# A change to a kernel

A Trainium2 kernel in raw Bass. Each change is traced through the code before it is run; then its result is given, and at the end why.

## The inputs

From the reference program:

~~~python
kernel_name = 'mk_decoder_preln_d4_seqx_r4_610c40'
~~~

The reference program's inputs, by name, type and shape:

~~~text
x: float32 [8, 256, 256]
ctx_1024: float32 [8, 256, 256]
mask_Bx1xSxS2_ik0: int32 [8, 1, 256, 256]
mask_Bx1xS2_ik0: int32 [8, 1, 256]
mask_BxS2_bk1: bool [8, 256]
L0_attn_in_proj_w: float32 [4864, 256]
L0_attn_in_proj_b: float32 [4864]
L0_attn_conv_w: float32 [2304, 4]
L0_attn_dt_bias: float32 [32]
L0_attn_A_log: float32 [32]
L0_attn_L: float32 [32, 15]
L0_attn_D: float32 [32]
L0_attn_norm_w: float32 [2048]
L0_attn_out_proj_w: float32 [256, 2048]
L0_attn_out_proj_b: float32 [256]
L0_xattn_Wq: float32 [256, 256]
L0_xattn_bq: float32 [256]
L0_xattn_Wk: float32 [256, 256]
L0_xattn_bk: float32 [256]
L0_xattn_Wv: float32 [256, 256]
L0_xattn_bv: float32 [256]
L0_xattn_Wo: float32 [256, 256]
L0_xattn_bo: float32 [256]
L0_ffn_gate_w: float32 [8, 256]
L0_ffn_gate_b: float32 [8]
L0_ffn_w1: float32 [8, 256, 256]
L0_ffn_b1: float32 [8, 256]
L0_ffn_w3: float32 [8, 256, 256]
L0_ffn_b3: float32 [8, 256]
L0_ffn_w2: float32 [8, 256, 256]
L0_ffn_b2: float32 [8, 256]
L0_ffn_ws1: float32 [512, 256]
L0_ffn_bs1: float32 [512]
L0_ffn_ws3: float32 [512, 256]
L0_ffn_bs3: float32 [512]
L0_ffn_ws2: float32 [256, 512]
L0_ffn_bs2: float32 [256]
L1_attn_Wq: float32 [256, 256]
L1_attn_Wk: float32 [256, 256]
L1_attn_Wv: float32 [256, 256]
L1_attn_Wo: float32 [256, 256]
L1_attn_bo: float32 [256]
L1_attn_w: float32 [16]
L1_attn_v: float32 [16]
L1_xattn_Wv: float32 [256, 256]
L1_xattn_Wk: float32 [256, 256]
L1_xattn_Wq: float32 [256, 256]
L1_xattn_Wo: float32 [256, 256]
L1_xattn_bo: float32 [256]
L1_ffn_w_gate: float32 [768, 256]
L1_ffn_w_up: float32 [768, 256]
L1_ffn_w_down: float32 [256, 768]
L2_attn_A: float32 [64]
L2_attn_B: float32 [64, 256]
L2_attn_C: float32 [256, 64]
L2_attn_D: float32 [256]
L2_attn_log_dt: float32 [256]
L2_ffn_switch_w: float32 [256, 8]
L2_ffn_switch_b: float32 [8]
L2_ffn_w1: float32 [8, 256, 1024]
L2_ffn_b1: float32 [8, 1024]
L2_ffn_w2: float32 [8, 1024, 256]
L2_ffn_b2: float32 [8, 256]
L3_attn_Wq: float32 [256, 256]
L3_attn_bq: float32 [256]
L3_attn_Wk: float32 [256, 256]
L3_attn_bk: float32 [256]
L3_attn_Wv: float32 [256, 256]
L3_attn_bv: float32 [256]
L3_attn_gamma: float32 [256]
L3_attn_beta: float32 [256]
L3_xattn_Wq: float32 [256, 512]
L3_xattn_Wkv: float32 [256, 1024]
L3_xattn_Wo: float32 [512, 256]
L3_xattn_ln_x_g: float32 [256]
L3_xattn_ln_x_b: float32 [256]
L3_xattn_ln_l_g: float32 [256]
L3_xattn_ln_l_b: float32 [256]
L3_xattn_ln_o_g: float32 [256]
L3_xattn_ln_o_b: float32 [256]
L3_ffn_gate_w: float32 [8, 256]
L3_ffn_we_gate: float32 [8, 256, 256]
L3_ffn_we_up: float32 [8, 256, 256]
L3_ffn_we_down: float32 [8, 256, 256]
L3_ffn_ws_gate: float32 [512, 256]
L3_ffn_ws_up: float32 [512, 256]
L3_ffn_ws_down: float32 [256, 512]
~~~

## The kernel

This version passes the check below. Parts that the changes do not touch are left out, as marked.

~~~python
from contextlib import ExitStack
import math
import numpy as np
import concourse.bass as bass
from concourse import mybir
P = 128
B, T, D = 8, 256, 256
N = B * T
NT = N // P
KD = D // P
TB = T // P
BLK = 512
# ... lines 13 to 80 left out
        nc, sig = self.nc, Signals(self.nc, tag)
# ... lines 82 to 97 left out
    sig = Signals(nc, tag)
# ... lines 99 to 118 left out
    sig = Signals(nc, tag)
# ... lines 120 to 193 left out
def routed(c, tag, top, F, gated, biases, renorm=False, capacity=None, shared=0):
    nc, w = c.nc, c.dram
    R, M, KINDS, SM = 8, F // P, 1 + gated, shared // P
    S = top * NT + R - 1
# ... lines 198 to 201 left out
    with ExitStack() as stack:
# ... lines 203 to 206 left out
        gate, gate_b = sb("gate", [P, KD, R]), sb("gate_b", [P, R])
        iota, less64 = sb("iota", [P, S]), sb("less64", [P, R])
        tri, tri16 = sb("tri", [P, 2, P]), sb("tri16", [P, 2, P], BF16)
        ones = sb("ones", [P, R])
        prob, tmp, spot = sb("prob", [P, NT, R]), sb("tmp", [P, NT, R]), sb("spot", [P, NT, R])
        onehot = [sb(f"onehot{k}", [P, NT, R]) for k in range(top)]
        taken = sb("taken", [P, NT + 1, R], BF16)
        best, wsum = sb("best", [P, top, NT]), sb("wsum", [P, NT])
        n_tiles, upto, before = sb("n_tiles", [P, R]), sb("upto", [P, R]), sb("before", [P, R])
        over, owner, owner_i = sb("over", [P, S, R]), sb("owner", [P, S]), sb("owner_i", [P, S], I32)
# ... lines 217 to 231 left out
        if biases:
            pairs += [(gate_b[:], w[f"{tag}_gate_b"].rearrange("(a n) -> a n", a=1).to_broadcast([P, R]))]
# ... lines 234 to 241 left out
        sig = Signals(nc, tag)
# ... lines 243 to 249 left out
        with nc.Block() as block:
# ... lines 251 to 253 left out
            logits = c.banks[7][:, 0:NT * R].rearrange("p (t e) -> p t e", t=NT)
            counts = c.banks[7][:, NT * R:(2 * NT + 1) * R]
# ... lines 256 to 260 left out
            counted = counts.rearrange("p (t e) -> p t e", e=R)
            @block.sync
            def _(sp):
# ... lines 264 to 271 left out
                for s in range(S):
                    e = sp.value_load(owner_i[0:1, s:s + 1], min_val=0, max_val=R - 1)
# ... lines 274 to 291 left out
            def _(pe):
# ... lines 293 to 352 left out
                for j in range(1, NT + 1):
                    last = mm(counts[:, j * R:], tri16[:, 1, :], flat[:, 0:(NT + 1 - j) * R], start=False, stop=(j == NT))
# ... lines 355 to 467 left out
            def _(dve):
# ... lines 469 to 483 left out
                bc = lambda a: a.unsqueeze(2).to_broadcast([P, NT, R])
                each = lambda a: a[:].unsqueeze(1).to_broadcast([P, NT, R])
# ... lines 486 to 488 left out
                v.tensor_scalar(less64[:], iota[:, 0:R], -64.0, None, ALU.add)
# ... lines 490 to 496 left out
                ch.link(v.tensor_reduce(best[:, 0, :], prob[:], AX.X, ALU.max))
                v.tensor_tensor(prob[:], prob[:], bc(best[:, 0, :]), ALU.subtract).then_inc(sig("centred"), 1)
                dve.wait_ge(sig("exp"), 1)
                ch.link(v.tensor_reduce(wsum[:], prob[:], AX.X, ALU.add))
                ch.link(v.reciprocal(wsum[:], wsum[:]))
                ch.link(v.tensor_tensor(prob[:], prob[:], bc(wsum[:]), ALU.mult))
                for k in range(top):
                    ch.link(v.tensor_reduce(best[:, k, :], prob[:], AX.X, ALU.max))
                    ch.link(v.tensor_tensor(tmp[:], prob[:], bc(best[:, k, :]), ALU.is_equal))
                    ch.link(v.scalar_tensor_tensor(out=tmp[:], in0=tmp[:], scalar=-64.0, in1=each(iota[:, 0:R]), op0=ALU.mult, op1=ALU.add))
                    ch.link(v.tensor_reduce(wsum[:], tmp[:], AX.X, ALU.min))
# ... lines 508 to 526 left out
                for k in range(top):
                    ch.link(v.tensor_tensor(tmp[:], onehot[k][:], spot[:], ALU.mult))
                    ch.link(v.tensor_reduce(place[:, k, :], tmp[:], AX.X, ALU.add))
                v.tensor_copy(place_i[:], place[:]).then_inc(sig("place"), 1)
                ch.link(v.tensor_tensor(over[:], upto[:].unsqueeze(1).to_broadcast([P, S, R]), iota[:].unsqueeze(2).to_broadcast([P, S, R]), ALU.is_le))
                ch.link(v.tensor_reduce(owner[:], over[:], AX.X, ALU.add))
                ch.link(v.tensor_scalar(owner[:], owner[:], float(R - 1), None, ALU.min))
                v.tensor_copy(owner_i[:], owner[:]).then_inc(sig("owner"), 1)
                if capacity:
                    ch.link(v.tensor_scalar(spot[:], counted[:, 0:NT, :], float(capacity), None, ALU.is_lt))
                    for k in range(top):
                        ch.link(v.tensor_tensor(tmp[:], onehot[k][:], spot[:], ALU.mult))
                        ch.link(v.tensor_reduce(wsum[:], tmp[:], AX.X, ALU.add))
# ... lines 540 to 622 left out
def softmax_attention(c, tag, H, rows, MQ, KT, DV, kind, scale, norm=None):
# ... lines 624 to 636 left out
    n, S = len(items), len(items[0][1])
# ... lines 638 to 654 left out
    with ExitStack() as stack:
# ... lines 656 to 751 left out
        sig = Signals(nc, tag)
        with nc.Fori(0, B // ROWS) as turn:
            with nc.Block() as block:
# ... lines 755 to 781 left out
                def _(pe):
# ... lines 783 to 826 left out
                    def scores(u):
                        r, first = divmod(u * G, n)
                        banks = []
                        for q in range(S):
                            for d in range(G):
# ... lines 832 to 834 left out
                                t, at, nk = segs[q]
                                m, mk, ps = parts(h)
                                last = nc.tensor.matmul(banks[d][:, at:at + nk], qT[r % 2][ps, m, t * P:(t + 1) * P], kT[r % 2][ps, mk, 0:nk],
# ... lines 838 to 847 left out
                    def weigh(u):
# ... lines 849 to 853 left out
                        for kt in range(KT):
                            for d in range(G):
# ... lines 856 to 858 left out
                                if twins == 2:
                                    at = 0 if causal and kt == 0 else P if causal else 0
                                    out = acc[0][rows_out, tile * T + at:(tile + 1) * T]
                                    come_from = pT[(u * G + d) % NPT][:, kt * T:(kt + 1) * T - at]
# ... lines 863 to 898 left out
                def _(act):
# ... lines 900 to 925 left out
                    def exponent(g):
# ... lines 927 to 930 left out
                        for e, (t, at, nk) in enumerate(items[i][1]):
                            nc.scalar.activation(p_sb[g % NP][:, at:at + nk], s_sb[g % NSB][:, at:at + nk], ACT.Exp,
# ... lines 933 to 964 left out
                def _(pool):
                    for r in range(ROWS):
                        for i, (h, segs) in enumerate(items):
# ... lines 968 to 972 left out
                            else:
                                for e, (t, at, nk) in enumerate(segs):
                                    one = p_sb[g % NP][:, at:at + nk]
# ... lines 976 to 978 left out
                def _(dve):
# ... lines 980 to 1027 left out
                    def maximum(g):
# ... lines 1029 to 1031 left out
                        if causal:
                            for e, (t, at, nk) in enumerate(items[i][1]):
                                last = vec.tensor_reduce(nm[:, i, e:e + 1], s[:, at:at + nk], AX.X, ALU.max, negate=True)
                        else:
                            last = vec.tensor_reduce(nm[:, i, :], s[:].rearrange("p (e s) -> p e s", e=S), AX.X, ALU.max, negate=True)
# ... lines 1037 to 1113 left out
def layer2_xattn(c):
    nc, w = c.nc, c.dram
    normalise(c, "n2x", c.x, dstT=c.xT)
    with ExitStack() as stack:
# ... lines 1118 to 1124 left out
        sig = Signals(nc, "L2x")
        with nc.Fori(0, B // ROWS) as turn:
            with nc.Block() as block:
# ... lines 1128 to 1189 left out
                def _(dve):
# ... lines 1191 to 1200 left out
                    for i, (r, t) in enumerate(items):
# ... lines 1202 to 1214 left out
                        vec.tensor_reduce(nmax[:, i:i + 1], scores[i % 3][:], AX.X, ALU.max, negate=True).then_inc(sig("max"), 1)
# ... lines 1216 to 1236 left out
def layer1_ffn(c):
    nc, w = c.nc, c.dram
    I = 768
# ... lines 1240 to 1245 left out
    with ExitStack() as stack:
# ... lines 1247 to 1259 left out
        def scale_of(ch, vec, t, factor=None):
# ... lines 1261 to 1272 left out
        def clip(ch, vec, a, low=True):
# ... lines 1274 to 1276 left out
        sig = Signals(nc, "L1f")
        with nc.Block() as block:
# ... lines 1279 to 1375 left out
            def _(dve):
                ch = Chain(dve, sig("dve_chain"))
                vec = nc.vector
                absmax = lambda o, a: vec.tensor_reduce(o, a, AX.X, ALU.max, apply_absolute_value=True)
                def dequantise(n):
                    a = nat[n].rearrange("p a b -> p (a b)").rearrange("p (g i) -> p g i", i=32)
                    wide = lambda t: t[:].unsqueeze(2).to_broadcast([P, 48, 32])
                    ch.link(vec.tensor_reduce(bs[:], a, AX.X, ALU.max, apply_absolute_value=True))
# ... lines 1384 to 1395 left out
                def of_units(which, n):
                    dve.wait_ge(sig("seen"), (which + 1) * UNITS)
                    ch.link(vec.tensor_reduce(s[n][:, 0:1], unit_max[:, which, :], AX.X, ALU.max))
# ... lines 1399 to 1436 left out
                vec.tensor_reduce(s["mix"][:, 0:1], mx[:, 0, :], AX.X, ALU.max).then_inc(sig("maxima"), 1)
# ... lines 1438 to 1455 left out
                vec.tensor_reduce(s["out"][:, 0:1], mx[:, 1, :], AX.X, ALU.max).then_inc(sig("maxima"), 1)
# ... lines 1457 to 1474 left out
def layer2_attn(c):
    nc, w = c.nc, c.dram
    L, S = 64, 64
# ... lines 1478 to 1481 left out
    with ExitStack() as stack:
# ... lines 1483 to 1486 left out
        with ExitStack() as inner:
# ... lines 1488 to 1496 left out
            with nc.Block() as block:
# ... lines 1498 to 1508 left out
                def _(dve):
# ... lines 1510 to 1517 left out
                    for k in range(KD):
                        dve.wait_ge(sig("powers"), k + 1)
                        ch.link(vec.tensor_tensor(ex[k][:], ex[k][:], cm[:, k, :].unsqueeze(1).to_broadcast([P, L, S]), ALU.mult))
                        ch.link(vec.tensor_reduce(taps[:, k, :], ex[k][:], AX.X, ALU.add))
# ... lines 1522 to 1539 left out
        both = [sb(f"both{k}", [P, B, HT]) for k in range(KD)]
# ... lines 1541 to 1543 left out
        sig = Signals(nc, "L2a")
# ... lines 1545 to 1613 left out
def layer3_attn(c):
    nc, w = c.nc, c.dram
    H, DH = 16, 16
    with ExitStack() as stack:
# ... lines 1618 to 1634 left out
        sig = Signals(nc, "L3a")
        with nc.Fori(0, B // 2) as turn:
            with nc.Block() as block:
# ... lines 1638 to 1694 left out
                def _(dve):
# ... lines 1696 to 1705 left out
                    for r in range(2):
# ... lines 1707 to 1721 left out
                        for t in range(TB):
                            last = vec.tensor_reduce(z[:, t, :], tmp[:, t, 0, :].rearrange("p (h d) -> p h d", h=H), AX.X, ALU.add)
# ... lines 1724 to 1785 left out
        sig = Signals(nc, "L0x_z")
# ... lines 1787 to 1797 left out
        sig = Signals(nc, "L0x")
# ... lines 1799 to 1934 left out
                    wide = lambda a: a[:].unsqueeze(1).to_broadcast([P, TB, D])
                    by_token = lambda bank: bank[:].rearrange("p (t d) -> p t d", t=TB)
                    flat = lambda a: a[:].rearrange("p t d -> p (t d)")
                    def raw_keys(r):
                        bank = d_ring.take(dve)
                        d_ring.empty(vec.tensor_tensor(rk[:], by_token(bank), wide(bk), ALU.add))
                        dve.wait_ge(d_ring.emptied, d_ring.n_out)
                        vec.tensor_scalar(ek[:], rk[:], 0.0, None, ALU.min).then_inc(sig("k_min"), 1)
                    def keys(r):
                        dve.wait_ge(sig("exp_k"), r + 1)
                        vec.scalar_tensor_tensor(out=flat(k[r % 2]), in0=flat(rk), scalar=0.0, in1=flat(ek),
                                                 op0=ALU.max, op1=ALU.add).then_inc(sig("k"), 1)
                    def divide(r):
                        dve.wait_ge(sig("inverse"), KD * (r + 1))
                        dve.wait_ge(sig("weighted"), STEPS * (r + 1))
                        for t in range(TB):
                            ts = slice(t * P, (t + 1) * P)
                            vec.tensor_tensor(cT[:, :, ts], acc[t][:, 0:D].rearrange("p (m t) -> p m t", m=KD), den[r % 2][:, :, ts],
                                              ALU.mult).then_inc(sig("cT"), 1)
                    def denominators(r):
                        bank, d = d_ring.take(dve), den[r % 2]
                        d_ring.empty(vec.tensor_tensor(d[:], q[r % 2][:], bank[:].rearrange("p (m t) -> p m t", m=KD), ALU.mult))
                        dve.wait_ge(d_ring.emptied, d_ring.n_out)
                        vec.tensor_scalar(d[:], d[:], 1e-6, None, ALU.add).then_inc(sig("den"), 1)
                    def invert(r, m):
                        dve.wait_ge(sig("den"), r + 1)
                        d = den[r % 2][:, m, :]
                        vec.reciprocal(d, d).then_inc(sig("inverse"), 1)
                    def add(r):
                        bank = d_ring.take(dve)
                        if r:
                            dve.wait_ge(sig("added"), r)
                        d_ring.empty(vec.tensor_tensor(y[:], by_token(bank), wide(bo), ALU.add))
                        dve.wait_ge(d_ring.emptied, d_ring.n_out)
                        xr = c.x[:, bass.ts(row_of(r), TB), :]
                        vec.tensor_tensor(xr, xr, y[:], ALU.add).then_inc(sig("added"), 1)
                    def masks(u):
                        if u >= 2:
                            dve.wait_ge(sig("weighted"), u - 1)
                        for d in range(G):
                            bank = s_ring.take(dve)
                            s_ring.empty(vec.tensor_tensor(att[(u % 2) * G + d][:], bank[:, 0:3 * P], causal[:], ALU.mult))
                    raw_keys(0)
                    keys(0)
                    for u in range(total):
                        r, gi = divmod(u, STEPS)
                        if gi == 3 and r + 1 < ROWS:
                            raw_keys(r + 1)
                        masks(u)
                        if gi == 0:
                            if r:
                                divide(r - 1)
                            denominators(r)
                        if gi in (1, 2):
                            invert(r, gi - 1)
                        if gi == 2 and r:
                            add(r - 1)
                        if gi == 3 and r + 1 < ROWS:
                            keys(r + 1)
                    divide(ROWS - 1)
                    add(ROWS - 1)
            sig.clear()
        sig.close()
def layer0_attn(c):
    nc, w = c.nc, c.dram
    H, HD, DI, KC = 32, 64, 2048, 4
    MH = H * 16 // P
    MX = 18
    NPX, NPH = MX // 2, H // 2
    PAIRS = B * NPH
# ... lines 2005 to 2013 stand in the diff
        rho, a = s // NPH + 1, s % NPH
        keys = [("XT", rho - 1, p) for p in (6, 7, 8)] if a == 0 and 1 <= rho <= B else []
        if rho < B:
            keys += [(what, rho, n) for what, n in A_AT.get(a, [])]
        if s % 2 == 1 and 0 <= s - 1 and s - 1 < PAIRS:
            keys.append(("F", s - 1, 0))
        if a == 3 and rho >= 2:
            keys.append(("SS", rho - 2, 0))
        if a % GRP == 2 and 0 <= s - 6 and s - 6 < PAIRS:
            keys.append(("O", (s - 6) // GRP, 0))
        if a % GRP == 3 and 0 <= s + 1 < PAIRS:
            keys.append(("E", s + 1, 0))
            keys += [("Z", s + 1, 0), ("Z", s + 3, 0)]
        return keys
    steps = range(FIRST, LAST)
    order = [key for s in steps for key in items_at(s)]
    index = {key: i for i, key in enumerate(order)}
    by_act = lambda key: key[0] in ("D", "X", "XT", "Z", "E")
    n_emptied = {key: sum(by_act(other) == by_act(key) for other in order[:i + 1]) for i, key in enumerate(order)}
    xt = [a[:].rearrange("p a b -> p (a b)").rearrange("p (t e) -> p t e", t=TB) for a in (c.ctx, c.ctxT)]
    with ExitStack() as stack:
        sb = c.tiles(stack, "L0a")
        wd = sb("wd", [P, 2, KD, MH * P])
        wout = sb("wout", [P, DI // P, D])
        norm = sb("norm", [P, DI // P])
        bz, bx, bd = sb("bz", [P, DI // P]), sb("bx", [P, MX]), sb("bd", [P, 2, MH])
        conv = sb("conv", [P, MX, KC])
        lcol, nega, dtb = sb("lcol", [P, MH]), sb("nega", [P, MH]), sb("dtb", [P, MH])
        dh, bo = sb("dh", [P, H]), sb("bo", [P, D])
        pick, pick8 = sb("pick", [P, 2, P]), sb("pick8", [P, GRP, P])
        um, vm, tri = sb("um", [P, T]), sb("vm", [P, P]), sb("tri", [P, P])
        ones = sb("ones", [P, P])
        row = lambda n: w[n].rearrange("(a n) -> a n", a=1)
        normalise(c, "n0a", c.x, dstT=c.xT, loads=[(wd[:, 0], w["L0a_wdl"]), (wd[:, 1], w["L0a_wdt"]), (wout[:], w["L0a_wout"]),
                          (norm[:], w["L0a_norm"]), (bz[:], w["L0a_bz"]),
                          (bx[:], w["L0a_bx"]), (bd[:], w["L0a_bd"]), (conv[:], w["L0a_conv"]), (lcol[:], w["L0a_l"]),
                          (nega[:], w["L0a_alog"]), (dtb[:], w["L0a_dtb"]), (dh[:], row("L0a_d").to_broadcast([P, H])),
                          (bo[:], row("L0a_bo").to_broadcast([P, D])), (pick[:], w["L0a_pick"]), (pick8[:], w["L0a_pick8"]), (um[:], w["L0a_u"]),
                          (vm[:], w["L0a_v"]), (tri[:], w["tri_strict_ones"][:, 0, :]), (ones[:], w["tri_strict_ones"][:, 1, :])])
        wx = [sb(f"wx{i}", [P, KD, 2 * P]) for i in range(3)]
        wz = [sb(f"wz{i}", [P, KD, GRP * P]) for i in range(2)]
        zT, yzT = sb("zT", [P, NZ, T]), sb("yzT", [P, NY, T])
        xc = [sb(f"xc{i}", [P, 2, KC - 1 + T]) for i in range(3)]
        xf = [sb(f"xf{i}", [P, 2, T]) for i in range(4)]
        bc = sb("bc", [P, 2, T])
        pre, sp = sb("pre", [P, 2, MH, T]), sb("sp", [P, 2, MH, T])
        gcT = sb("gcT", [P, MH, T])
        R, R8 = ([sb(f"{n}{i}", [P, MH, k]) for i in range(2)] for n, k in (("R", T), ("R8", P)))
        nb, coef = ([sb(f"{n}{i}", [P, TB, H]) for i in range(2)] for n in ("nb", "coef"))
        qk = [sb(f"qk{i}", [P, 3 * P]) for i in range(2)]
        gend = sb("gend", [P, MH, TB])
        rise = [sb(f"rise{i}", [P, GRP, P]) for i in range(2)]
        qdiag, dtmp = sb("qdiag", [P, TB]), sb("dtmp", [P, TB, P])
        ru = [sb(f"ru{i}", [P, 2, T]) for i in range(2)]
        ex = [sb(f"ex{i}", [P, 2, T]) for i in range(3)]
        xs = [sb(f"xs{i}", [P, TB, T]) for i in range(2)]
        source_w, xw = [sb(f"source_w{i}", [P, H]) for i in range(2)], [sb(f"xw{i}", [P, T]) for i in range(2)]
        far = [sb(f"far{i}", [P, 2, P]) for i in range(2)]
        sum_sq, sq = sb("sum_sq", [P, 2 * T]), [sb(f"sq{i}", [P, 2 * T]) for i in range(2)]
        yacc = sb("yacc", [P, TB, D])
        ss = sb("ss", [P, TB, 4])
        sig = Signals(nc, "L0a_c")
        with nc.Block() as block:
            @block.scalar
            def _(act):
                nc.scalar.activation(nega[:], nega[:], ACT.Exp).then_inc(sig("a"), 1)
            @block.vector
            def _(dve):
                vec = nc.vector
# ... lines 2083 to 2092 left out
        sig = Signals(nc, "L0a")
        with nc.Block() as block:
# ... lines 2095 to 2106 left out
            def _(sync):
                for s in steps:
                    for what, rho, n in items_at(s):
                        if what == "X":
                            q = chunk(rho, n)
                            if q >= 3:
                                sync.wait_ge(sig("misc"), index[("X", *divmod(q - 3, NPX))] + 1)
# ... lines 2114 to 2124 left out
            def _(pe):
# ... lines 2126 to 2133 left out
                def project(rho, p):
                    bank, x, q = claim(("X", rho, p)), rows_of(rho), chunk(rho, p)
# ... lines 2136 to 2147 left out
                def turn(rho, p):
                    bank = claim(("XT", rho, p))
# ... lines 2150 to 2159 left out
                def turn_rows(what, rho, t):
                    bank = claim((what, rho, t))
                    pe.wait_ge(sig("direct" if what == "TU" else "offset"), rho + 1)
                    for m in range(MH):
                        last = tp(bank[:, m * P:(m + 1) * P], (pre if what == "TU" else sp)[:, 1, m, t * P:(t + 1) * P], c.ident[:])
# ... lines 2165 to 2190 left out
                def picks(g):
                    r, i = divmod(g, NPH)
                    if i == 0:
                        pe.wait_ge(sig("R"), r + 1)
                    two = [None, None]
                    for j in range(2):
                        for d in range(2):
# ... lines 2198 to 2201 left out
                            last = mm(two[d][:, j * T:(j + 1) * T], pick[rows, j, :], R[r % 2][rows, h // 8, :], start=True, stop=True)
# ... lines 2203 to 2220 left out
                def values(g):
# ... lines 2222 to 2225 left out
                    if i % 2 == 0:
                        taken(pe, ("XT", r, i // 2 + 1))
# ... lines 2228 to 2239 left out
                for s in steps:
# ... lines 2241 to 2246 left out
                    for what, rho, n in items_at(s):
                        if what in ("TU", "TN"):
                            turn_rows(what, rho, n)
                        else:
                            {"X": project, "D": decays, "XT": turn, "QK": inner, "Z": gate, "O": output, "SS": squares, "F": across, "E": rises}[what](rho, n)
            @block.scalar
            def _(act):
# ... lines 2254 to 2256 left out
                def exps(g):
# ... lines 2258 to 2263 left out
                    for j in range(2):
                        for b in range(TB):
                            at, h = j * T + b * P, 2 * i + j
                            last = a(ex[g % 3][:, j, b * P:(b + 1) * P], bank[:, at:at + P], ACT.Exp, bias=nb[r % 2][:, b, h:h + 1])
# ... lines 2268 to 2278 left out
                def decays(rho, n):
                    key = ("D", rho, n)
                    bank = turned_out(act, key)
                    if n == 0 and rho:
                        act.wait_ge(sig("R"), rho)
                    if n == 2 and rho:
                        taken(act, ("TU", rho - 1, 1))
                    i, m = n // 2, n % 2 * 2
                    for j in range(2):
                        last = a(pre[:, i, m + j, :], bank[:, j * T:(j + 1) * T], ACT.Identity, bias=bd[:, i, m + j:m + j + 1],
                                 scale=lcol[:, m + j:m + j + 1] if i == 0 else 1.0)
                    empty(last, key)
                def biased(rho, p):
                    key, q = ("X", rho, p), chunk(rho, p)
                    bank = turned_out(act, key)
                    if q >= 3:
                        act.wait_ge(sig("conv"), 2 * (q - 2))
                    for j in range(2):
                        last = a(xc[q % 3][:, j, KC - 1:], bank[:, j * T:(j + 1) * T], ACT.Identity, bias=bx[:, 2 * p + j:2 * p + j + 1])
                    empty(last, key)
                def first_tap(rho, p):
                    q = chunk(rho, p)
                    taken(act, ("X", rho, p))
                    if q >= 4:
                        rho_, p_ = divmod(q - 4, NPX)
                        if p_:
                            turned_out(act, ("XT", rho_, p_))
                        else:
                            act.wait_ge(sig("silu"), q - 3)
                    for j in range(2):
                        a(xf[q % 4][:, j, :], xc[q % 3][:, j, 0:T], ACT.Copy, scale=conv[:, 2 * p + j, 0:1]).then_inc(sig("tap"), 1)
                def silu(rho, p):
                    q = chunk(rho, p)
                    act.wait_ge(sig("conv"), 2 * (q + 1))
                    if p == 0 and rho:
                        turned_out(act, ("QK", rho - 1, 0))
                    a((bc if p == 0 else xf[q % 4])[:], xf[q % 4][:], ACT.Silu).then_inc(sig("silu"), 1)
                def take_x(rho, p):
                    key = ("XT", rho, p)
                    bank = turned_out(act, key)
                    if p == 1 and rho >= 2:
                        act.wait_ge(sig("valued"), NPH * (rho - 1))
                    empty(a(xt[rho % 2][:, :, (p - 1) * T:p * T], bank[:].rearrange("p (t e) -> p t e", t=TB), ACT.Copy), key)
                def gates(g):
                    key = ("Z", g, 0)
                    bank = turned_out(act, key)
                    if g + 1 >= NZ:
                        act.wait_ge(sig("yz"), g + 2 - NZ)
                    for d in range(2):
                        i = (g + d) % NPH
                        last = a(zT[:, (g + d) % NZ, :], bank[:, d * T:(d + 1) * T], ACT.Silu, bias=bz[:, i:i + 1])
                    empty(last, key)
                def square(g):
                    r, k = g // NPH, g % NPH // 2
                    act.wait_ge(sig("yz"), g + 2)
                    if k == 0 and r:
                        turned_out(act, ("SS", r - 1, 0))
                    n = (NPH // 2 - 1) * r + k
                    if k and n >= 3:
                        act.wait_ge(sig("summed"), n - 2)
                    pair = yzT[:, g % NY:g % NY + 2, :].rearrange("p k t -> p (k t)")
                    a(sq[n % 2][:] if k else sum_sq[:], pair, ACT.Square).then_inc(sig("squared"), 1)
                for s in steps:
                    rho, at = s // NPH + 1, s % NPH
                    if 0 <= s < PAIRS:
                        exps(s)
                    if at == 0 and 1 <= rho <= B:
                        for p in (6, 7, 8):
                            take_x(rho - 1, p)
                    if rho < B:
                        for what, n in A_AT.get(at, []):
                            if what == "D":
                                decays(rho, n)
                            if what == "X":
                                biased(rho, n)
                                first_tap(rho, n)
                            if what == "XT" and at == 4:
                                pass
                            elif what == "XT":
                                take_x(rho, n)
                        if at == 4:
                            for i in range(2):
                                act.wait_ge(sig("magnitude"), 2 * rho + i + 1)
                                a(sp[:, i], sp[:, i], ACT.Exp, scale=-1.0).then_inc(sig("exp"), 1)
                            for i in range(2):
# ... lines 2364 to 2372 stand in the diff
                    if s % 2 == 0 and 0 <= s - 4 < PAIRS:
                        square(s - 4)
                    if at in SILU_AT:
                        if rho < B:
                            for p in SILU_AT[at]:
                                silu(rho, p)
                        if 0 <= s + 1 < PAIRS:
                            take_rises(s + 1)
                            gates(s + 1)
                            gates(s + 3)
                    if at == 4 and rho >= 2:
                        act.wait_ge(sig("mean_sq"), rho - 1)
                        a(ss[:, :, 2], ss[:, :, 1], ACT.Sqrt).then_inc(sig("rms"), 1)
            @block.gpsimd
            def _(pool):
                tt = nc.gpsimd.tensor_tensor
                def add_squares(g):
                    r, k = g // NPH, g % NPH // 2
                    pool.wait_ge(sig("squared"), g // 2 + 1)
                    if k:
                        n = (NPH // 2 - 1) * r + k
                        if k > 1:
                            pool.wait_ge(sig("summed"), n - 1)
                        tt(sum_sq[:], sum_sq[:], sq[n % 2][:], ALU.add).then_inc(sig("summed"), 1)
                for s in steps:
                    if s % 2 == 0 and 0 <= s - 4 < PAIRS:
                        add_squares(s - 4)
            @block.vector
            def _(dve):
                ch = Chain(dve, sig("dve_chain"))
                vec = nc.vector
                f = lambda a: a.rearrange("p m t -> p (m t)")
                def empty(ins, key):
                    ins.then_inc(emptied_by(key), 1)
                by_head = lambda a: a.rearrange("p t (h d) -> p t h d", d=HD)
                def values(n):
                    r, p = n // (NPH // 2), n % (NPH // 2) + 1
                    taken(dve, ("XT", r, p))
                    dve.wait_ge(sig("coef"), r + 1)
                    if n >= 2:
                        dve.wait_ge(sig("valued"), 2 * (n - 1))
                    hs = slice((p - 1) * 4, p * 4)
                    vec.tensor_tensor(by_head(xs[n % 2][:]), by_head(xt[r % 2][:, :, (p - 1) * T:p * T]),
                       coef[r % 2][:, :, hs].unsqueeze(3).to_broadcast([P, TB, 4, HD]), ALU.mult).then_inc(sig("xs"), 1)
                    if p == 1:
                        dve.wait_ge(sig("far_scales"), 2 * (r + 1))
                    vec.tensor_tensor(xw[n % 2][:].rearrange("p (h d) -> p h d", d=HD), by_head(xt[r % 2][:, :, (p - 1) * T:p * T])[:, 0],
                       source_w[r % 2][:, hs].unsqueeze(2).to_broadcast([P, 4, HD]), ALU.mult).then_inc(sig("xw"), 1)
                def across(g):
                    bank = turned_out(dve, ("F", g, 0))[:, 0:T].rearrange("p (d t) -> p d t", d=2)
                    taken(dve, ("E", g - g % GRP, 0))
                    empty(vec.tensor_tensor(far[g // 2 % 2][:], bank, rise[g // GRP % 2][:, g % GRP:g % GRP + 2, :], ALU.mult), ("F", g, 0))
                def convolve(rho, p):
                    q = chunk(rho, p)
                    for i in range(1, KC):
                        for j in range(2):
                            if i == 1:
                                dve.wait_ge(sig("tap"), 2 * q + j + 1)
                            else:
                                dve.wait_ge(sig("add_tap"), 4 * q + 2 * (i - 2) + j + 1)
                            vec.scalar_tensor_tensor(out=xf[q % 4][:, j, :], in0=xc[q % 3][:, j, i:i + T], scalar=conv[:, 2 * p + j, i:i + 1],
                                                     in1=xf[q % 4][:, j, :], op0=ALU.mult,
                                                     op1=ALU.add).then_inc(sig("conv" if i == KC - 1 else "add_tap"), 1)
                def masked_rows(g):
                    bank = rv.take(dve)
                    if g >= 2:
                        dve.wait_ge(rs.filled, g - 1)
                    ins = vec.tensor_tensor(ru[g % 2][:], bank[:].rearrange("p (j t) -> p j t", j=2),
                                            um[:].unsqueeze(1).to_broadcast([P, 2, T]), ALU.mult)
                    ins.then_inc(sig("ru"), 1)
                    dve.wait_ge(sig("ru"), g + 1)
                    vec.sem_inc(rv.emptied, 1)
                def attend(g):
                    dve.wait_ge(rs.emptied, g + 1)
                    near = qk[g // NPH % 2][:].rearrange("p (k t) -> p k t", k=3)[:, 0:3:2, :]
                    weights = ex[g % 3][:].rearrange("p j (b t) -> p j b t", b=TB)
                    vec.tensor_tensor(weights, weights, near.unsqueeze(1).to_broadcast([P, 2, TB, P]), ALU.mult).then_inc(sig("att"), 1)
                def gated(g):
                    dve.wait_ge(sig("valued"), g + 1)
                    taken(dve, ("Z", g - g % 2, 0))
                    if g >= NY:
                        turned_out(dve, ("O", (g - NY) // GRP, 0))
                        dve.wait_ge(sig("squared"), (g - NY) // 2 + 1)
                    taken(dve, ("F", g - g % 2, 0))
                    ch.link(vec.tensor_tensor(y_bank[:, P:T], y_bank[:, P:T], far[g // 2 % 2][:, g % 2, :], ALU.add))
                    vec.tensor_tensor(yzT[:, g % NY, :], y_bank[:, 0:T], zT[:, g % NZ, :], ALU.mult).then_inc(sig("yz"), 1)
                def magnitude(rho, i):
                    taken(dve, ("D", rho, 2 * i + 1))
                    vec.scalar_tensor_tensor(out=f(sp[:, i]), in0=f(pre[:, i]), scalar=-1.0, in1=f(pre[:, i]),
                                             op0=ALU.mult, op1=ALU.max).then_inc(sig("magnitude"), 1)
                def softplus(rho):
                    for i in range(2):
                        dve.wait_ge(sig("log1p"), 2 * rho + i + 1)
# ... lines 2466 to 2480 stand in the diff
                            last = vec.tensor_tensor_scan(gcT[:, m, ts], ones[:], g[:, m, ts], 0.0, ALU.mult, ALU.add)
                    ch.link(last)
                    by_block = gcT[:].rearrange("p m (b t) -> p m b t", b=TB)
                    ch.link(vec.tensor_copy(gend[:], by_block[:, :, :, P - 1]))
                    ch.link(vec.tensor_tensor(by_block, by_block, gend[:].unsqueeze(3).to_broadcast([P, MH, TB, P]), ALU.subtract))
                heads = lambda bank: bank[:].rearrange("p (h j) -> p h j", j=16)[:, :, 0]
                def products(rho):
                    key = ("QK", rho, 0)
                    bank = turned_out(dve, key)
                    vec.tensor_tensor(dtmp[:, 0, :], bank[:, 0:P], c.ident[:], ALU.mult)
                    ch.link(vec.tensor_tensor(dtmp[:, 1, :], bank[:, T:T + P], c.ident[:], ALU.mult))
                    of_row = qk[rho % 2]
                    vec.tensor_tensor(of_row[:, 0:P], bank[:, 0:P], tri[:], ALU.mult)
                    vec.tensor_copy(of_row[:, P:T], bank[:, P:T])
                    empty(vec.tensor_tensor(of_row[:, T:3 * P], bank[:, T:3 * P], tri[:], ALU.mult), key)
                    taken(dve, key)
                    ch.link(vec.tensor_reduce(qdiag[:], dtmp[:], AX.X, ALU.add))
                def direct(rho):
                    for t in range(TB):
                        key = ("TU", rho, t)
                        bank = turned_out(dve, key)
                        empty(vec.tensor_scalar(coef[rho % 2][:, t, :], heads(bank), qdiag[:, t:t + 1], None, ALU.mult), key)
                    taken(dve, ("TU", rho, TB - 1))
                    vec.tensor_tensor(coef[rho % 2][:], coef[rho % 2][:], dh[:].unsqueeze(1).to_broadcast([P, TB, H]), ALU.add).then_inc(sig("coef"), 1)
                def levels(rho):
                    dve.wait_ge(sig("logs"), 2 * rho + 1)
                    ch.link(vec.tensor_tensor(f(sp[:, 0]), f(sp[:, 0]), f(pre[:, 0]), ALU.min))
                    ch.link(vec.tensor_tensor(f(R[rho % 2][:]), f(sp[:, 0]), f(gcT[:]), ALU.add))
                    vec.tensor_tensor(R8[rho % 2][:], R[rho % 2][:, :, P:T], gend[:, :, 1:TB].to_broadcast([P, MH, P]), ALU.add).then_inc(sig("R"), 1)
                def offset(rho):
                    dve.wait_ge(sig("logs"), 2 * rho + 2)
                    vec.tensor_tensor(f(sp[:, 1]), f(sp[:, 1]), f(gcT[:]), ALU.subtract).then_inc(sig("offset"), 1)
                def biases(rho):
                    for t in range(TB):
                        key = ("TN", rho, t)
                        bank = turned_out(dve, key)
                        empty(vec.tensor_copy(nb[rho % 2][:, t, :], heads(bank)), key)
                    taken(dve, ("TN", rho, TB - 1))
                    vec.sem_inc(sig("nb"), 1)
                def output(q):
                    key = ("O", q, 0)
                    bank = turned_out(dve, key)[:].rearrange("p (t d) -> p t d", t=TB)
                    empty(vec.tensor_copy(yacc[:], bank) if q % 4 == 0 else vec.tensor_tensor(yacc[:], yacc[:], bank, ALU.add), key)
                    taken(dve, key)
                def mean_square(r):
                    key = ("SS", r, 0)
                    bank = turned_out(dve, key)
                    empty(vec.tensor_scalar(ss[:, :, 1], bank[:, 0:TB], 1.0 / DI, 1e-5, ALU.mult, ALU.add), key)
                    taken(dve, key)
                    vec.sem_inc(sig("mean_sq"), 1)
                def finish(r):
                    dve.wait_ge(sig("rms"), r + 1)
                    ch.link(vec.reciprocal(ss[:, :, 3], ss[:, :, 2]))
                    for t in range(TB):
                        last = vec.scalar_tensor_tensor(out=yacc[:, t, :], in0=yacc[:, t, :], scalar=ss[:, t, 3:4], in1=bo[:], op0=ALU.mult, op1=ALU.add)
                    ch.link(last)
                    xr = c.x[:, r * TB:(r + 1) * TB, :]
                    vec.tensor_tensor(xr, xr, yacc[:], ALU.add)
                for s in steps:
                    rho, at = s // NPH + 1, s % NPH
                    if 0 <= s + 2 < PAIRS:
                        masked_rows(s + 2)
                    if 2 <= s <= PAIRS + 1:
                        gated(s - 2)
                    if 0 <= s < PAIRS:
                        attend(s)
                    if s % 2 == 0 and 0 <= s < PAIRS:
                        values(s // 2)
                    if s % 2 == 1 and 0 <= s - 1 < PAIRS:
                        across(s - 1)
                    if rho < B:
                        if at == 2:
                            magnitude(rho, 0)
                        if at == 3:
                            magnitude(rho, 1)
                        if at == 4:
# ... lines 2557 to 2569 stand in the diff
                    if at % GRP == 2 and 0 <= s - 6 < PAIRS:
                        output((s - 6) // GRP)
                    if at == 3 and rho >= 2:
                        mean_square(rho - 2)
                    if at == 5 and rho >= 2:
                        finish(rho - 2)
        sig.clear()
        sig.close()
def pack(inputs):
    i = {k: np.asarray(v) for k, v in inputs.items()}
    a = {}
    def rows(w):
        s = w.shape
        return np.ascontiguousarray(np.moveaxis(w.reshape(*s[:-2], s[-2] // P, P, s[-1]), -3, -2))
    def cols(v):
        return np.ascontiguousarray(np.swapaxes(v.reshape(*v.shape[:-1], v.shape[-1] // P, P), -1, -2))
    tok = lambda v: np.ascontiguousarray(v.reshape(NT, P, D).transpose(1, 0, 2))
    tr = lambda v: np.swapaxes(v, -1, -2)
    a["x"], a["ctx"] = tok(i["x"]), tok(i["ctx_1024"])
    a["ident"] = np.eye(P, dtype=np.float32)
    a["spare_ids"] = (np.arange(P)[:, None] + P * np.arange(SPARE // P)[None, :]).astype(np.float32)
    a["row_ids"] = (SPARE + np.arange(P)[:, None, None] + N * np.arange(2)[None, :, None] + P * np.arange(NT)[None, None, :]).astype(np.float32)
    earlier = (np.arange(P)[:, None] < np.arange(P)[None, :]).astype(np.float32)
    a["tri_strict_ones"] = np.stack([earlier, np.ones((P, P), np.float32)], 1)
    spread = lambda v: np.broadcast_to(v[:, None, :], (v.shape[0], P, v.shape[1]))
    def experts(tag, gate, ups, down, biases=None, down_b=None):
        parts = [rows(u).reshape(8, P, -1) for u in ups] + [rows(down).reshape(8, P, -1)]
        if biases:
            parts += [cols(b) for b in biases] + [spread(down_b)]
        a[f"{tag}_gate"], a[f"{tag}_w"] = rows(gate), np.concatenate(parts, 2)
    def shared(tag, ups, down):
        a[f"{tag}_s_up"], a[f"{tag}_s_down"] = np.stack([rows(u) for u in ups], 1), rows(down)
    experts("L0f", i["L0_ffn_gate_w"].T, [tr(i["L0_ffn_w1"]), tr(i["L0_ffn_w3"])], tr(i["L0_ffn_w2"]),
            [i["L0_ffn_b1"], i["L0_ffn_b3"]], i["L0_ffn_b2"])
    shared("L0f", [i["L0_ffn_ws1"].T, i["L0_ffn_ws3"].T], i["L0_ffn_ws2"].T)
    a["L0f_gate_b"] = i["L0_ffn_gate_b"]
    a["L0f_s_b"] = np.stack([cols(i["L0_ffn_bs1"]), cols(i["L0_ffn_bs3"])], 1)
    a["L0f_s_down_b"] = i["L0_ffn_bs2"]
    experts("L2f", i["L2_ffn_switch_w"], [i["L2_ffn_w1"]], i["L2_ffn_w2"], [i["L2_ffn_b1"]], i["L2_ffn_b2"])
    a["L2f_gate_b"] = i["L2_ffn_switch_b"]
    experts("L3f", i["L3_ffn_gate_w"].T, [tr(i["L3_ffn_we_gate"]), tr(i["L3_ffn_we_up"])], tr(i["L3_ffn_we_down"]))
    shared("L3f", [i["L3_ffn_ws_gate"].T, i["L3_ffn_ws_up"].T], i["L3_ffn_ws_down"].T)
    pack_attention(i, a, rows, cols, tr)
    return {k: np.ascontiguousarray(v) for k, v in a.items()}
def pack_attention(i, a, rows, cols, tr):
    t = np.arange(P)
    dist = np.abs(t[:, None] - t[None, :])
    dist1 = np.abs(P + t[:, None] - np.arange(T)[None, :])
    a["twin"] = (t[:, None] // 16 % 2 == np.arange(2)).astype(np.float32)
    a["distance"] = np.concatenate([dist, dist1], 1).astype(np.float32)
    a["future_neg"] = np.where(t[None, :] > t[:, None], -1e36, 0.0).astype(np.float32)
    a["L1a_wq"], a["L1a_wk"] = rows(i["L1_attn_Wq"]), rows(i["L1_attn_Wk"])
    a["L1a_wv"], a["L1a_wo"] = rows(i["L1_attn_Wv"]), rows(i["L1_attn_Wo"])
    a["L1a_bo"], a["L1a_w"], a["L1a_v"] = i["L1_attn_bo"], i["L1_attn_w"], i["L1_attn_v"]
    a["L1x_wq"], a["L1x_wk"] = rows(i["L1_xattn_Wq"].T), rows(i["L1_xattn_Wk"].T)
    a["L1x_wv"], a["L1x_wo"] = rows(i["L1_xattn_Wv"].T), rows(i["L1_xattn_Wo"].T)
    a["L1x_bo"] = i["L1_xattn_bo"]
    a["mask_pairs"] = i["mask_Bx1xSxS2_ik0"].reshape(B, TB, P, T).transpose(0, 2, 1, 3)
    a["mask_keys"] = i["mask_Bx1xS2_ik0"]
    a["mask_bool"] = i["mask_BxS2_bk1"].reshape(B, 1, T)
    a["L3x_wq"], a["L3x_wo"] = rows(i["L3_xattn_Wq"]), rows(i["L3_xattn_Wo"])
    a["L3x_wk"], a["L3x_wv"] = rows(i["L3_xattn_Wkv"][:, :512]), rows(i["L3_xattn_Wkv"][:, 512:])
    a["L3x_ln"] = np.stack([cols(i[f"L3_xattn_ln_{n}"]) for n in ("l_g", "l_b", "x_g", "x_b")], 1)
    a["L3x_og"], a["L3x_ob"] = i["L3_xattn_ln_o_g"], i["L3_xattn_ln_o_b"]
    for n in ("up", "gate", "down"):
        o, k = i[f"L1_ffn_w_{n}"].shape
        a[f"L1f_{n}"] = i[f"L1_ffn_w_{n}"].reshape(o // P, P, k).transpose(1, 0, 2)
    a["L2a_c"] = i["L2_attn_C"].reshape(KD, P, 64).transpose(1, 0, 2)
    a["L2a_b"] = i["L2_attn_B"].T.reshape(KD, P, 64).transpose(1, 0, 2)
    a["L2a_a"], a["L2a_d"], a["L2a_ldt"] = i["L2_attn_A"], cols(i["L2_attn_D"]), cols(i["L2_attn_log_dt"])
# ... lines 2640 to 2697 left out
        sig = Signals(nc, "last")
# ... lines 2699 to 2716 left out
~~~

## The check

Each version is built for the chip and then run in the instruction-level simulator with its race detector on. The run must end, and the outputs must be finite and agree with the reference within bounds. A version can fail by a data race, a semaphore race, a deadlock, NaN or inf, wrong values, a read of memory that it has not written, or a refusal by the build. The simulator fills memory that was never written with NaN and refuses most reads of bytes that still belong to an earlier tile. The race detector takes semaphore waits and drains, with what follows from them, as order. Queue order serves between TensorE's matmuls and transposes, except in the row-tile case below; on another engine it does not order a compute instruction's write after an earlier compute instruction's read, whatever the distance. It also counts as data races, when nothing orders them, two engines on one PSUM bank and 32-partition quadrant, reads included; two matmuls from different row tiles of one tiling mode into one bank and quadrant; and two Pool instructions in which different Q7 cores both read or both write the same 16 partitions, the cores being counted from each operand's start partition. A wait on an engine's compute instruction covers its earlier compute instructions. Most reads of SBUF or PSUM bytes last written under another tensor's name are refused, padding included.

## Change 1, to the kernel above

~~~diff
--- before.py
+++ after.py
@@ -2005,9 +2005,9 @@
     GRP = 4
     NZ, NY = 7, 6
     A_AT = {0: [("X", 0), ("X", 1)], 1: [("D", 0)], 2: [("D", 1), ("D", 2)], 3: [("D", 3), ("X", 2)], 4: [("XT", 1), ("QK", 0)],
-            6: [("TU", 0), ("TU", 1)], 7: [("X", 3)], 8: [("X", 4), ("XT", 2), ("TN", 0), ("TN", 1)], 9: [("X", 5)], 10: [("X", 6)],
-            12: [("X", 7), ("XT", 3), ("XT", 4), ("XT", 5)], 13: [("X", 8)]}
-    CONV_AT = {0: 0, 1: 1, 3: 2, 7: 3, 8: 4, 9: 5, 10: 6, 12: 7, 13: 8}
+            7: [("TU", 0), ("TU", 1)], 8: [("X", 3), ("XT", 2)], 9: [("X", 4)], 10: [("X", 5)],
+            12: [("X", 6), ("XT", 3), ("XT", 4), ("XT", 5), ("TN", 0), ("TN", 1)], 13: [("X", 7)], 14: [("X", 8)]}
+    CONV_AT = {0: 0, 1: 1, 3: 2, 8: 3, 9: 4, 10: 5, 12: 6, 13: 7, 14: 8}
     SILU_AT = {3: (0, 1), 7: (2,), 11: (3, 4, 5), 15: (6, 7, 8)}
     FIRST, LAST = -NPH, PAIRS + 6
     def items_at(s):
@@ -2364,9 +2364,9 @@
                                 act.wait_ge(sig("exp"), 2 * rho + i + 1)
                                 a(sp[:, i], sp[:, i], ACT.Ln, bias=1.0).then_inc(sig("log1p"), 1)
                             take_x(rho, 1)
-                        if at == 9:
+                        if at == 13:
                             far_scales(rho)
-                        if at == 6:
+                        if at == 7:
                             act.wait_ge(sig("floored"), rho + 1)
                             a(sp[:, 0], sp[:, 0], ACT.Ln).then_inc(sig("logs"), 1)
                             a(sp[:, 1], sp[:, 1], ACT.Ln).then_inc(sig("logs"), 1)
@@ -2466,15 +2466,18 @@
                         last = vec.scalar_tensor_tensor(out=f(sp[:, i]), in0=f(pre[:, i]), scalar=0.0, in1=f(sp[:, i]),
                                                         op0=ALU.max, op1=ALU.add)
                     ch.link(last)
-                def scan(rho):
+                def direct_rows(rho):
+                    vec.tensor_tensor(f(pre[:, 1]), f(sp[:, 0]), f(sp[:, 1]), ALU.mult).then_inc(sig("direct"), 1)
+                def floors(rho):
                     g = R[rho % 2]
-                    vec.tensor_tensor(f(pre[:, 1]), f(sp[:, 0]), f(sp[:, 1]), ALU.mult).then_inc(sig("direct"), 1)
                     for m in range(MH):
                         last = vec.tensor_scalar(g[:, m, :], sp[:, 1, m, :], nega[:, m:m + 1], None, ALU.mult)
                     ch.link(last)
                     dve.wait_ge(sig("direct"), rho + 1)
                     vec.tensor_scalar(f(sp[:, 0]), f(sp[:, 0]), 1e-9, None, ALU.max)
                     vec.tensor_scalar(f(sp[:, 1]), f(sp[:, 1]), 1e-37, None, ALU.max).then_inc(sig("floored"), 1)
+                def scan(rho):
+                    g = R[rho % 2]
                     for m in range(MH):
                         for t in range(TB):
                             ts = slice(t * P, (t + 1) * P)
@@ -2557,13 +2560,17 @@
                             softplus(rho)
                             products(rho)
                         if at == 5:
+                            direct_rows(rho)
+                        if at == 6:
+                            floors(rho)
+                        if at == 7:
                             scan(rho)
-                        if at == 6:
                             direct(rho)
+                        if at == 9:
+                            offset(rho)
+                        if at == 11:
                             levels(rho)
-                        if at == 7:
-                            offset(rho)
-                        if at == 8:
+                        if at == 12:
                             biases(rho)
                         if at in CONV_AT:
                             convolve(rho, CONV_AT[at])
~~~

### Trace

1. The diff, hunk by hunk.
   - `A_AT`: TU moves from 6 to 7. X3..X8 move to 8, 9, 10, 12, 13, 14. TN moves from 8 to 12. XT2 stays at 8 and XT3..5 stay at 12. `CONV_AT` follows. This reorders `order`, `index`, `n_emptied` and the shared PSUM banks handed out by `claim`.
   - ACT: `far_scales` moves from 9 to 13 (`source_w`). The Ln pair moves from 6 to 7 (`sp`, semaphores `floored`, `logs`).
   - DVE: the old `scan` splits into `direct_rows` (`pre[:, 1]`, `direct`), `floors` (`R`, `sp`, `floored`) and `scan` (`gcT`, `gend`).
   - DVE calls: direct_rows at 5, floors at 6, scan and direct at 7, offset at 9, levels at 11, biases at 12.

2. Does the split lose an order between the halves? `direct_rows` reads `sp` after softplus's `ch.link(last)`. `floors` writes `R[rho % 2]`, links it, and then has `dve.wait_ge(sig("direct"), rho + 1)` before it overwrites `sp`. The scan at step 7 reads `g`, whose writer was linked in `floors`. Closed by that link and that wait.

3. Do single buffers that now live longer get overwritten early? `pre[:, 0]` is read by `levels` at 11. Its next writer is `decays(rho+1, 0)` at step 1 of the next row, which waits `sig("R")` for `rho + 1`, and `levels` makes that increment. `pre[:, 1]` is rewritten by D2, after `taken(act, ("TU", rho - 1, 1))`. `sp[:, 1]` is read by PE for TN at 12 and rewritten by `magnitude(rho+1, 1)` at 3, after `biases` has waited for the turned bank on the DVE. `gcT` is read at 9 and 11 and rewritten at 7 of the next row, with many chain links between. The lifetimes close, except that the D2 wait relies on the count behind `taken`, which step 6 examines.

4. Is `R` ready in time? Row `rho` is first consumed by `masked_rows(s + 2)` at `at == 14` and by rises at 15, and `levels` runs at 11. `far_scales` at 13 follows `biases` at 12. Its body is left out, as is the exact step of `picks`, but the visible consumers leave room.

5. Does the X chain still turn round?
   - silu(3,4,5) at 11 needs convolutions at 8, 9, 10. silu(6,7,8) at 15 needs 12, 13, 14.
   - `first_tap` waits for the turn four chunks back, or for that chunk's silu where its p is 0. X5 at 10 needs XT1 at 4. X6 at 12 needs XT2 at 8. X7 at 13 needs XT3 at 12. X8 at 14 needs XT4 at 12. The next X1 at 0 needs XT6, which `items_at` puts first in that step.
   - No cycle appears. The ACT order at 8 (X3, XT2) and at 12 (X6, XT3, XT4, XT5) matches the item order.

6. Does the DVE still empty its items in the order of `order`? The counts depend on it: `n_emptied[key]` is the number of same-engine items up to that key's position in `order`. Take s = 7: rho = 1, at = 7, B = 8, PAIRS = 128. `items_at(7)` adds `("TU",1,0)`, `("TU",1,1)` from `A_AT`, then `("F",6,0)` because s is odd, then `("E",8,0)`, `("Z",8,0)`, `("Z",10,0)`. With c DVE items before them, `n_emptied` is c+1 for TU0, c+2 for TU1 and c+3 for F.
   - The DVE loop at s = 7 runs `across(s - 1)` first, under `if s % 2 == 1`, and only later `direct(rho)` under `if at == 7`. Its real increments are F at c+1, TU0 at c+2 and TU1 at c+3.
   - Before the change TU sat at 6, TN at 8 and QK at 4. Those steps are even, so no F shared a step with them. SS at 3 follows F on both sides. Only TU at the odd step 7 breaks the agreement. TN at 12 is even and stays consistent.

7. When does it first matter? In the first preparation row, s = -9 also has at = 7, but F needs `0 <= s - 1`, so nothing is swapped. s = 7 is the first bad trip, and s = 23, 39, ... up to 103 repeat it (rho < 8).

8. What does the shifted count do inside `direct(1)`? For t = 0 and t = 1 it writes `coef[1][:, t, :]` from the turned bank, each with `empty(...)`. Then comes `taken(dve, ("TU", rho, TB - 1))`, a wait for c+2. F and TU0 already supply c+2. The wait therefore passes without covering the TU1 instruction. The following `vec.tensor_tensor(coef[rho % 2][:], coef[rho % 2][:], ...)` reads and writes `coef[1][:, 1, :]` while its producer may still be in flight. The Trainium skill's Vector engine page says the DRAIN does not make a same-engine read-after-write safe. No chain link stands between the two. This is an unordered pair on the same SBUF bytes.

9. What does it do to the PSUM banks? The body of `claim` is left out, so the number of shared banks is not printed.
   - With three banks, E sits three places after TU0 and reuses its bank. The PE waits for DVE count c+1, which F's emptying already gives. The PE may then write the bank that `direct` is still to read. Z on TU1's bank waits only for c+2, with the same effect.
   - With two banks, F itself would reuse TU0's bank and wait for c+1. The DVE is held in `across`, waiting for F to be turned, so it could not empty anything and both would stop.
   - With four or more, a later claim still waits a count one too low, and step 8 stands.

10. Can the bank count be narrowed? The eight banks also serve the `rv` ring, the `rs` ring and `y_bank`. `picks` fills two banks at once and `ru` alternates in two. Two, two and one would leave three for the shared items. That is plausible but not printed.

11. Could the misordered count be called a semaphore race? All the increments in question come from the DVE in its own program order, so their sequence is fixed. The wait is merely met by an earlier one than intended. The damage is in the data accesses.

12. Weighing. The retimed arithmetic, `sp`, `gcT` and the X chain close. The fault is the emptying order at s = 7: F before TU on the DVE against TU before F in `order`. With three or more shared banks it shows as an unordered access, either PE writing E or Z over an unread TU bank or the read of `coef[1][:, 1, :]` behind a wait already met. With only two shared banks it would be a deadlock. The forecast is a data race, with deadlock as the alternative.

Verdict before the run: it fails with a data race (chance of passing: 4 in 100).

### Result

The version failed with a data race.

~~~text
PsumBankConflict: PSUM bank conflict (core 0): DVE READ(bank5) and the earlier PE WRITE(bank5) both use PSUM bank 5, partitions 0-31, and nothing orders them: the earlier instruction is PE instruction #296 and engine DVE is only synchronized with PE instructions through #292.
Prior Instruction I-915 :  PE Matmult out=[dt.float32@bank5_set+384:[[512, 128], [1, 128]]] in=[dt.float32@L0a_R80_set+256:[[512, 128], [1, 128]], dt.float32@L0a_pick8_set+384:[[512, 128], [1, 128]]] start_tensor_calc=True stop_tensor_calc=True tile_size=(128, 128) tile_position=(0, 0)  update:S[L0a_misc]++1
Current Instruction I-8118 : DVE TensorScalarPtr wait:S[L0a_misc]>=46 out=[dt.float32@L0a_coef1_set:[[64, 128], [1, 32]]] in=[dt.float32@bank5_set:[[512, 128], [16, 32]], dt.float32@L0a_qdiag_set:[[2, 128], [1, 1]]] op0=AluOpType.mult reverse0=False op1=AluOpType.bypass reverse1=False apply_transpose=False is_tensor_scalar_addr=False is_scalar_tensor_tensor=False is_tensor_tensor_scan=False negate_second_output=False  update:S[L0a_misc_emptied_dve]++1
~~~

## Trying a fix

Steps 6 and 9 found this. DVE's wait for `L0a_misc` 46 is TU0 of row 1 at s = 7. PE #296 is the last matmul of `("E",8,0)`, three places later, already in bank 5. The repair must make DVE empty TU0 and TU1 before F.

~~~diff
--- before.py
+++ after.py
@@ -2550,6 +2550,4 @@
                     if s % 2 == 0 and 0 <= s < PAIRS:
                         values(s // 2)
-                    if s % 2 == 1 and 0 <= s - 1 < PAIRS:
-                        across(s - 1)
                     if rho < B:
                         if at == 2:
@@ -2575,4 +2573,6 @@
                         if at in CONV_AT:
                             convolve(rho, CONV_AT[at])
+                    if s % 2 == 1 and 0 <= s - 1 < PAIRS:
+                        across(s - 1)
                     if at % GRP == 2 and 0 <= s - 6 < PAIRS:
                         output((s - 6) // GRP)
~~~

With `across` after the row's preparation, the DVE empties TU0, TU1, F at step 7 and still F before SS at step 3, as `order` has it. `gated` needs each F only in a later step. The risk is a wait in the preparation that depends on F being emptied, or an order that the earlier wait in `across` lent. The printed waits rest on items before F, so neither appears likely; left-out bodies keep some doubt. Chance of passing: 83 in 100.

The patched version passed the check.

The pass confirms the swapped emptying order of TU and F as the cause; the patched version was not run on a chip. The patch is a cure: the DVE now empties in the sequence of `order`. It also moves `across` behind the preparation at the other odd steps up to 13 while `rho < B`, where only step 7 needed the move. The repair did not have to make the DVE empty TU0 and TU1 before F: putting F ahead of the `A_AT` keys in `items_at` would make `order` agree with the DVE instead. Calling `direct(rho)` ahead of `across` at step 7 would be another place. Neither was run.

## Why change 1 failed

The deciding rule comes from the code: `n_emptied` is right only if each engine empties in the sequence of `order`. Before the change TU stood at an even step, where no F could precede it on the DVE.

A chip could be harmed, depending on timing (not run). `heads(bank)` would take rise values from overwritten columns. The Trainium skill's PSUM page adds that a colliding PE write and VectorE read raises an error and mostly gives wrong data.

The trace in hindsight. Step 6 decided it by comparing the emptying sequence on the DVE with `order` at s = 7. Step 9's three-bank case gave the exact pair.

Recounted: TU0 of row 1 is entry 46 of `order`, and the bad trips run 7, 23, ... 103.

Steps 9 and 10 rested on the left-out `claim` and guessed three shared banks. E reusing TU0's bank 5 fits that, which discards the two-bank deadlock. Step 8's second fault, the early-met wait before the `coef` update, follows from the same swap. The message does not report it, and the corrected order removes it as well. The `far_scales` and `picks` doubts in step 4 rested on left-out lines; the patched version keeps those placements and passes.

To carry over. When items are moved between steps of a schedule whose waits use counts computed from one list, compare for each engine the list's order inside every changed step with the order of the calls in that engine's loop, including items that appear only on odd or even steps.
